# A change to a kernel

A Trainium2 kernel in raw Bass. Each change is traced through the code before it is run; then its result is given, and at the end why.

## The inputs

From the reference program:

~~~python
kernel_name = 'mk_decoder_preln_d1_seqx_r4_6ab490'
~~~

The reference program's inputs, by name, type and shape:

~~~text
x: float32 [8, 256, 512]
ctx_2048: float32 [8, 256, 512]
L0_attn_w_qkv: float32 [1536, 512]
L0_attn_w_out: float32 [512, 512]
L0_xattn_encoding: float32 [2, 1, 1, 512, 16]
L0_xattn_Wq: float32 [256, 256]
L0_xattn_bq: float32 [256]
L0_xattn_Wk: float32 [256, 256]
L0_xattn_bk: float32 [256]
L0_xattn_Wv: float32 [256, 256]
L0_xattn_bv: float32 [256]
L0_xattn_Wm: float32 [256, 256]
L0_xattn_bm: float32 [256]
L0_ffn_Wg: float32 [16, 512]
L0_ffn_W1: float32 [16, 352, 512]
L0_ffn_W3: float32 [16, 352, 512]
L0_ffn_W2: float32 [16, 512, 352]
L0_ffn_Ws1: float32 [704, 512]
L0_ffn_Ws3: float32 [704, 512]
L0_ffn_Ws2: float32 [512, 704]
~~~

## The kernel

This version passes the check below. Parts that the changes do not touch are left out, as marked.

~~~python
import numpy as np
import concourse.bass as bass
from concourse import mybir
from contextlib import ExitStack
P = 128
B, S, D = 8, 256, 512
T = B * S
NT = T // P
H = 16
G = 512
DC = D // P
HD = D // H
CH = S
CC = CH // P
XHD = CH // H
E, GR, EG = 16, 4, 4
# ... lines 17 to 19 left out
I = 352
IC = (I + P - 1) // P
IP = IC * P
I_ROWS = [min(P, I - c * P) for c in range(IC)]
EW = 2 * DC * I
WC = EW + IC * D
# ... lines 26 to 45 left out
AX = mybir.AxisListType
# ... lines 47 to 63 left out
def layer_norm(nc, name, x_sb, xn, ident, rows=None, source=None, before=lambda block: None, after=lambda block: None):
    with ExitStack() as ctx:
        sb = lambda n, s, d: ctx.enter_context(nc.sbuf_tensor(f"{name}_{n}", s, d))
        sem = lambda n: ctx.enter_context(nc.semaphore(f"{name}_{n}"))
# ... lines 68 to 72 left out
        pair = sb("pair", [P, 4, 2, D], F16)
# ... lines 74 to 87 left out
        def _(dve):
# ... lines 89 to 97 left out
            nc.vector.tensor_scalar(std[:, :], moments[:, :, 1], EPS, None, ALU.add).then_inc(moments_ready, 1)
# ... lines 99 to 105 left out
            def keep_rows(t):
                dve.wait_ge(low_ready, t + 1)
                nc.vector.tensor_copy(rows[:, t, :, :], pair[:, t % 4, :, :]).then_inc(row_kept, 1)
            normalise(0)
            normalise(1)
            for t in range(NT):
# ... lines 112 to 114 left out
                nc.vector.tensor_tensor(pair[:, t % 4, 1, :], norm[:, t % 4, :], pair[:, t % 4, 0, :],
                                        ALU.subtract).then_inc(low_ready, 1)
                if rows is not None and t:
                    keep_rows(t - 1)
            if rows is not None:
                keep_rows(NT - 1)
        @block.scalar
        def _(act):
# ... lines 123 to 129 left out
            for t in range(NT):
                act.wait_ge(norm_ready, t + 1)
                if t >= 4:
                    act.wait_ge(turn_ready, t - 3)
                    if rows is not None:
                        act.wait_ge(row_kept, t - 3)
                nc.scalar.activation(pair[:, t % 4, 0, :], norm[:, t % 4, :], ACT.Copy).then_inc(high_ready, 1)
# ... lines 137 to 141 left out
        def _(pe):
            for t in range(NT):
# ... lines 144 to 146 left out
                for h in range(2):
                    for c in range(DC):
                        last = nc.tensor.transpose(turned[:, t % 4, h, c, :],
                                                   pair[:, t % 4, h, c * P:(c + 1) * P], ident[:, :])
                last.then_inc(turn_ready, 1)
        after(block)
class WeightSplit:
# ... lines 154 to 167 left out
    def programs(self, block, jobs, arrived, done):
# ... lines 169 to 174 left out
        def _(act):
            for n, (_dram, raw, pair) in enumerate(jobs):
                act.wait_ge(loaded[n], arrived[n])
                nc.scalar.activation(pair[0], raw, ACT.Copy).then_inc(high_ready, 1)
        @block.gpsimd
        def _(pool):
            for n, (_dram, raw, pair) in enumerate(jobs):
                pool.wait_ge(high_ready, done + n + 1)
                nc.gpsimd.tensor_tensor(pair[1], raw, pair[0], ALU.subtract).then_inc(low_ready, 1)
def self_attention(nc, split, x_sb, ident, x_dram, wqkv_dram, wout_dram, slot_rows, slot_outs, cleared):
    SCALE = float(HD) ** -0.5
    with ExitStack() as ctx:
        sb = lambda n, s, d: ctx.enter_context(nc.sbuf_tensor(f"sa_{n}", s, d))
        pb = lambda n, s, d: ctx.enter_context(nc.psum_tensor(f"sa_{n}", s, d))
        sem = lambda n: ctx.enter_context(nc.semaphore(f"sa_{n}"))
# ... lines 190 to 206 left out
        qs = sb("qs", [P, H, G], F16)
        ks = sb("ks", [P, H, G], F16)
        v = sb("v", [P, 4, D], F32)
        ones = sb("ones", [P, HD], F32)
        mx = sb("mx", [P, 4, H], F32)
        nm = sb("nm", [P, 4, H], F16)
        nmf = sb("nmf", [P, 4, H], F32)
        mt = sb("mt", [H, G], F16)
        pt = sb("pt", [P, 4, 2, G], F32)
# ... lines 216 to 220 left out
        sc = pb("sc", [P, 4, G], F32)
# ... lines 222 to 225 left out
        spilled, stacked, maxed, score_done = sem("spilled"), sem("stacked"), sem("maxed"), sem("score_done")
        neg_ready, mt_done, mt_ready, row_loaded = sem("neg_ready"), sem("mt_done"), sem("mt_ready"), sem("row_loaded")
        st_done, exp_done, pv_done, norm_done = sem("st_done"), sem("exp_done"), sem("pv_done"), sem("norm_done")
        y_high, y_low, dve_chain = sem("y_high"), sem("y_low"), sem("dve_chain")
        UNITS, SCORES, PAIRS = 16, 24, 16
# ... lines 231 to 233 left out
        with nc.Block() as block:
# ... lines 235 to 252 left out
            def _(dve):
                nc.vector.memset(ks[PB:PR, :, :], 1.0).then_inc(made_f, 1)
        block = ctx.enter_context(nc.Block())
        @block.tensor
        def _(pe):
            with pe.Fori(0, T // G) as g:
# ... lines 259 to 268 left out
                for bb in range(2):
                    for hq in range(4):
                        for part in range(3):
                            if n >= 4:
                                pe.wait_ge(maxed, SCORES * g + n - 3)
                            bank = sc[:, n % 4, :]
# ... lines 275 to 279 left out
                            for k in range(heads):
                                h = 4 * hq + (2 * (part - 1) if part else 0) + k
                                last = nc.tensor.matmul(bank[:, k * keys:(k + 1) * keys],
                                                        qs[0:QB, h, q0:q0 + P],
                                                        ks[0:QB, h, bb * S:bb * S + keys],
                                                        start=False, stop=(k == heads - 1), skip_group_check=True)
                            last.then_inc(score_done, 1)
# ... lines 287 to 289 left out
                mtp = pv[0:H, 0:G // 2].bitcast(F16)
# ... lines 291 to 293 left out
                def transposed_scores(p):
                    hq, bb, jj = p // 4, p // 2 % 2, p % 2
                    if p >= 2:
                        pe.wait_ge(exp_done, PAIRS * g + p - 1)
                    for i in range(2):
                        h, bank = 4 * hq + 2 * jj + i, sc[:, 2 * (p % 2) + i, :]
                        k0 = bb * S
                        nc.tensor.matmul(bank[:, 0:3 * P], identb[:, :], maskt[:, :, :].rearrange("p a c -> p (a c)"),
                                         start=True, stop=False, skip_group_check=True)
                        nc.tensor.matmul(bank[:, 0:S], ks[0:PR, h, k0:k0 + P], qs[0:PR, h, k0:k0 + S],
                                         start=False, stop=False, skip_group_check=True)
                        last = nc.tensor.matmul(bank[:, S:S + P], ks[0:PR, h, k0 + P:k0 + S],
                                                qs[0:PR, h, k0 + P:k0 + S], start=False, stop=True,
                                                skip_group_check=True)
                    last.then_inc(st_done, 1)
                def values(qd):
                    hq, bb = qd // 2, qd % 2
                    pe.wait_ge(exp_done, PAIRS * g + 2 * qd + 2)
# ... lines 312 to 315 left out
                    for out, values_of in zip(weighed(hq), (True, False)):
                        for kt in range(2):
                            for j in range(4):
                                pr = pt[:, (2 * qd + j // 2) % 4, j % 2, :]
                                lhs = v[:, 2 * bb + kt, (4 * hq + j) * HD:(4 * hq + j + 1) * HD] if values_of \
                                    else ones[:, :]
                                cols = slice(bb * S, bb * S + S) if kt == 0 else slice(bb * S + P, bb * S + S)
                                last = nc.tensor.matmul(out[j * HD:(j + 1) * HD, cols], lhs,
                                                        pr[:, 0:S] if kt == 0 else pr[:, S:S + P],
                                                        start=(kt == 0), stop=(kt == 1), skip_group_check=True,
# ... lines 326 to 330 left out
                for qd in range(8):
                    for p in (2 * qd + 2, 2 * qd + 3):
                        if p < PAIRS:
                            transposed_scores(p)
                    values(qd)
# ... lines 336 to 339 left out
        def _(dve):
            dve.sem_inc(proj_free, 2)
            dve.sem_inc(norm_done, 1)
            with dve.Fori(0, T // G) as g:
# ... lines 344 to 352 left out
                for bb in range(2):
                    for hq in range(4):
                        for part in range(3):
                            dve.wait_ge(score_done, SCORES * g + n + 1)
                            if part == 0:
                                out, heads = mx[:, 2 * bb, 4 * hq:4 * hq + 4], 4
                            else:
                                h0 = 4 * hq + 2 * (part - 1)
                                out, heads = mx[:, 2 * bb + 1, h0:h0 + 2], 2
                            nc.vector.reduce_max(out, sc[:, n % 4, :].rearrange("p (h k) -> p h k", h=heads),
                                                 AX.X).then_inc(maxed, 1)
                            n += 1
                dve.wait_ge(maxed, SCORES * g + SCORES)
                link.then_wait(nc.vector.tensor_scalar(nmf[:, :, :], mx[:, :, :], -1.0, M_CLAMP, ALU.mult, ALU.min))
                nc.vector.tensor_scalar(nm[:, :, :], nmf[:, :, :], -M_CLAMP, None, ALU.max).then_inc(neg_ready, 1)
                for hq in range(4):
# ... lines 369 to 371 left out
                    values, sums = weighed(hq)
# ... lines 373 to 375 left out
                    nc.vector.tensor_tensor(yf[:, hq % 2, :], values, rden[:, :], ALU.mult).then_inc(norm_done, 1)
                for t in range(4):
                    dve.wait_ge(proj_done, UNITS * g + 12 + t + 1)
                    nc.vector.tensor_tensor(x_sb[:, 4 * g + t, :], proj[:, t % 2, :], x_sb[:, 4 * g + t, :],
                                            ALU.add).then_inc(proj_free, 1)
                assert link.n == DVE_LINKS
        @block.scalar
        def _(act):
            with act.Fori(0, T // G) as g:
# ... lines 385 to 388 left out
                nc.scalar.activation(mt[:, :], pv[0:H, 0:G // 2].bitcast(F16), ACT.Copy).then_inc(mt_ready, 1)
# ... lines 390 to 392 left out
                for p in range(PAIRS):
                    act.wait_ge(st_done, PAIRS * g + p + 1)
                    if p >= 4:
                        act.wait_ge(pv_done, 8 * g + p // 2 - 1)
                    nc.scalar.activation(pt[:, p % 4, :, 0:3 * P], sc[:, 2 * (p % 2):2 * (p % 2) + 2, 0:3 * P],
                                         ACT.Exp, scale=SCALE).then_inc(exp_done, 1)
# ... lines 399 to 410 left out
        def _(sp):
            with sp.Fori(0, T // G) as g:
                for side in range(2):
# ... lines 414 to 418 left out
                    tile, parts = (ks, (0, 1, 0)) if side else (qs, (0, 0, 1))
# ... lines 420 to 423 left out
                zero = lambda rows, z: sp.dma_start(
                    rows.rearrange("(a p) n -> p a n", p=P),
                    z.rearrange("p (o n) -> p o n", o=1).to_broadcast([P, rows.shape[0] // P, z.shape[1]])
# ... lines 427 to 432 left out
                sp.dma_start(qs[PB:PR, :, :], mt[:, :]).then_inc(row_loaded, 16)
def row_moments(nc, name, x_sb, mean, rstd, beside):
    with ExitStack() as ctx:
        sb = lambda n, s, d: ctx.enter_context(nc.sbuf_tensor(f"{name}_{n}", s, d))
        sem = lambda n: ctx.enter_context(nc.semaphore(f"{name}_{n}"))
# ... lines 438 to 444 left out
        def _(dve):
# ... lines 446 to 452 left out
            nc.vector.tensor_scalar(std[:, :], moments[:, :, 1], EPS, None, ALU.add).then_inc(moments_ready, 1)
            link(nc.vector.tensor_copy(mean[:, :], moments[:, :, 0]))
            dve.wait_ge(std_ready, 1)
            nc.vector.reciprocal(rstd[:, :], std[:, :])
        @block.scalar
        def _(act):
            act.wait_ge(moments_ready, 1)
            nc.scalar.activation(std[:, :], std[:, :], ACT.Sqrt).then_inc(std_ready, 1)
def cross_attention(nc, split, x_sb, ctx_dram, enc_dram, w_dram, b_dram, bv_dram, wm_dram, bm_dram, we_dram, we_pairs):
    SCALE = float(XHD) ** -0.5
    PAIRS, QUADS, GROUPS, SLOTS = H // 2, 16, 4, 3
# ... lines 464 to 471 stand in the diff
        for what, ahead, k in USERS:
            if 0 <= t + ahead < B:
                before[what, t + ahead, k] = len(before)
    with ExitStack() as ctx:
        sb = lambda n, s, d: ctx.enter_context(nc.sbuf_tensor(f"ca_{n}", s, d))
        pb = lambda n, s, d: ctx.enter_context(nc.psum_tensor(f"ca_{n}", s, d))
        sem = lambda n: ctx.enter_context(nc.semaphore(f"ca_{n}"))
# ... lines 479 to 499 left out
        bv = sb("bv", [P, H, XHD], F32)
# ... lines 501 to 504 left out
        qs = sb("qs", [P, SLOTS, PAIRS, G], F16)
        ks = sb("ks", [P, SLOTS, PAIRS, G], F16)
        va = sb("va", [P, 2, 4, H, 2 * XHD], F32)
        identh = sb("identh", [P, P], F16)
        mx = sb("mx", [P, GROUPS, 4, 4], F32)
# ... lines 510 to 512 left out
        pt = sb("pt", [P, 8, G], F32)
# ... lines 514 to 520 left out
        sc = pb("sc", [P, RING, G], F32)
        st = pb("st", [P, RING, G], F32)
# ... lines 523 to 528 left out
        spilled, stacked, maxed = sem("spilled"), sem("stacked"), sem("maxed")
        score_done, st_done = [sem(f"score_done{a}") for a in range(2)], [sem(f"st_done{a}") for a in range(2)]
        neg_ready = sem("neg_ready")
        row_loaded = [sem(f"row_loaded{g}") for g in range(GROUPS)]
        exp_done, pv_done, norm_done = sem("exp_done"), sem("pv_done"), sem("norm_done")
# ... lines 534 to 538 left out
        with nc.Block() as block:
# ... lines 540 to 558 left out
            def _(dve):
                one_pair = float(np.array([1, 1], np.float16).view(np.float32)[0])
                nc.vector.memset(ks[:, :, :, :].rearrange("p s h n -> p (s h n)").bitcast(F32), one_pair
# ... lines 562 to 565 left out
                nc.vector.tensor_scalar(sign[:, :], signi[:, :], 2.0, -1.0, ALU.mult, ALU.add).then_inc(made, 1)
# ... lines 567 to 574 left out
        def _(pe):
# ... lines 576 to 579 left out
            def project(u, e):
# ... lines 581 to 585 left out
                free("project", e, u)
# ... lines 587 to 589 left out
            def values(kt, c):
                free("values", c, kt)
                split_product(nc, proj[:, 0:CH], lambda a, k: cx[:, c % 2, a, k, kt * P:(kt + 1) * P],
                              lambda p, k: w[:, p, 2, k, :], CC).then_inc(filled, 1)
            def turn_maxima(g, c):
                pe.wait_ge(neg_ready, GROUPS * c + g + 1)
                free("maxima", c, g)
                mtp = proj[0:4, 0:G // 2].bitcast(F16)
                for t in range(4):
                    last = nc.tensor.transpose(mtp[:, t * P:(t + 1) * P], nm[:, g, t, :], identh[:, :])
                last.then_inc(filled, 1)
            def project_out(oc, b):
                pe.wait_ge(y_low, GROUPS * b + GROUPS)
# ... lines 603 to 628 stand in the diff
                    pe.wait_ge(emptied, before["values", b, 3] + 1)
                pe.wait_ge(exp_done, 4 * (QUADS * b + qd) + 4)
# ... lines 631 to 637 stand in the diff
                last.then_inc(pv_done, 1)
# ... lines 639 to 654 stand in the diff
                    if maxima and qd in (5, 9, 13):
                        turn_maxima(qd // 4 - 1, c)
                    if maxima and qd in (10, 11, 12, 14):
                        values((10, 11, 12, 14).index(qd), c)
                    if attend:
                        weigh_values(b, qd)
            turns(turn)
        @block.vector
        def _(dve):
# ... lines 664 to 668 left out
                normalise(j, 0)
            def swap(u, e):
                dve.wait_ge(emptied, before["project", e, u] + 1)
                if 4 * e + u >= 2:
                    dve.wait_ge(rotated, 4 * e + u - 1)
                nc.vector.memset(waited[:, u:u + 1], 0.0)
                nc.vector.stream_shuffle(rf[:, u % 2, :], tf[:, u, :], [i ^ 1 for i in range(32)]).then_inc(swapped, 1)
            def add(u, e):
# ... lines 677 to 685 stand in the diff
                return link(nc.vector.tensor_scalar(nmf[:, g, :, :], mx[:, g, :, :], -1.0, M_CLAMP, ALU.mult, ALU.min))
            def clamp(g, c, negated):
                dve.wait_ge(dve_chain, negated)
                nc.vector.tensor_scalar(nm[:, g, :, :], nmf[:, g, :, :], -M_CLAMP, None, ALU.max).then_inc(neg_ready, 1)
            def turn_weighed(hq, b):
                dve.wait_ge(pv_done, QUADS * b + 4 * hq + 4)
                nc.vector.transpose(turned[:, :, :].rearrange("p a b -> p (a b)"), pv[:, :]).then_inc(turned_out, 1)
            def invert(hq, b):
# ... lines 694 to 705 left out
            def keep_values(kt, c):
                dve.wait_ge(filled, before["values", c, kt] + 1)
                nc.vector.tensor_tensor(va[:, c % 2, kt, :, 0:XHD], proj[:, 0:CH].rearrange("p (h d) -> p h d", h=H),
                                        bv[:, :, :], ALU.add).then_inc(emptied, 1)
            def residual(oc, b):
                dve.wait_ge(filled, before["out", b, oc] + 1)
                nc.vector.scalar_tensor_tensor(x_sb[:, 2 * b + oc, :], proj[:, :], bm[:, oc:oc + 1],
                                               x_sb[:, 2 * b + oc, :], ALU.add, ALU.add).then_inc(emptied, 1)
            def turn(t, attend, maxima, projects, pairs, ends):
                b, c, e, f = t, t + 1, t + 2, t + 3
                for qd in range(QUADS):
                    g = qd // 4 - 1
                    weighed = qd % 4 == 0 and (attend if qd else ends)
                    grouped = qd % 4 == 0 and (maxima if qd else attend)
                    hq, of, to = (g, b, c) if qd else (3, b - 1, b)
                    if maxima:
                        maximum(c, qd, 0)
                    if weighed:
# ... lines 724 to 729 stand in the diff
                        keep_values((11, 12, 13, 15).index(qd), c)
                    if maxima:
                        maximum(c, qd, 1)
                    if grouped:
# ... lines 734 to 752 stand in the diff
                            normalise(j, f)
            turns(turn)
        @block.scalar
        def _(act):
            def split_piece(b, m):
                n = PIECES[m % NP][1]
                act.wait_ge(w_loaded[m % 3], 16 * (WP // 3 * b + m // 3 + 1))
                if WP // 2 * b + m // 2:
# ... lines 761 to 765 left out
            def c_high_part(f):
                act.wait_ge(c_loaded, 16 * f + 16)
                if f >= 2:
                    act.wait_ge(filled, before["values", f - 2, 3] + 1)
# ... lines 770 to 773 left out
            def out(u, e):
                act.wait_ge(filled, before["project", e, u] + 1)
# ... lines 776 to 778 left out
            def high_part(u, e):
                act.wait_ge(rotated, 4 * e + u + 1)
                if e:
                    act.wait_ge(spilled, 32 * (4 * (e - 1) + u + 1))
                nc.scalar.activation(qk[:, 0, u, :], tf[:, u, :], ACT.Copy).then_inc(high_ready, 1)
            def y_high_part(hq, b):
                act.wait_ge(norm_done, GROUPS * b + hq + 1)
                if b:
                    act.wait_ge(filled, before["out", b - 1, 1] + 1)
                nc.scalar.activation(yt[:, 0, hq, :], yf[:, hq % 2, :], ACT.Copy).then_inc(y_high, 1)
            def keep_maxima(g, c):
# ... lines 790 to 800 stand in the diff
                for qd in range(QUADS):
                    if attend:
                        exponent(b, qd, 0)
# ... lines 804 to 823 stand in the diff
                        split_piece(b, qd - FIRST_PIECE)
                if pairs:
                    c_high_part(f)
            turns(turn)
        @block.gpsimd
        def _(pool):
            def c_low_part(f):
                pool.wait_ge(c_high, f + 1)
# ... lines 832 to 839 left out
            def roll(u, e):
                pool.wait_ge(swapped, 4 * e + u + 1)
                nc.gpsimd.tensor_tensor(tf[:, u, :], tf[:, u, :], freq[:, 0, :], ALU.mult).then_inc(rolled, 1)
                nc.gpsimd.tensor_tensor(rf[:, u % 2, :], rf[:, u % 2, :], freq[:, 1, :], ALU.mult).then_inc(rolled, 1)
            def low_part(u, e):
                pool.wait_ge(high_ready, 4 * e + u + 1)
                nc.gpsimd.tensor_tensor(qk[:, 1, u, :], tf[:, u, :], qk[:, 0, u, :], ALU.subtract).then_inc(low_ready, 1)
            def y_low_part(hq, b):
                pool.wait_ge(y_high, GROUPS * b + hq + 1)
                nc.gpsimd.tensor_tensor(yt[:, 1, hq, :], yf[:, hq % 2, :], yt[:, 0, hq, :],
                                        ALU.subtract).then_inc(y_low, 1)
            def low_piece(b, m):
                n = PIECES[m % NP][1]
                pool.wait_ge(w_high, WP * b + m + 1)
                nc.gpsimd.tensor_tensor(wpair[:, m % 2, 1, 0:n], wraw[:, m % 3, 0:n], wpair[:, m % 2, 0, 0:n],
                                        ALU.subtract).then_inc(w_low, 1)
# ... lines 856 to 870 stand in the diff
                        low_piece(b, qd - FIRST_PIECE)
                if pairs:
                    c_low_part(f)
            turns(turn)
        @block.sync
        def _(sp):
            def load_context(f):
                sp.dma_start(rawc[:, :, :], ctx_dram[CC * f:CC * f + CC].rearrange("t p d -> p t d")
# ... lines 879 to 887 left out
            def spill(u, e):
                sp.wait_ge(low_ready, 4 * e + u + 1)
                if e:
                    sp.wait_ge(stacked, 16 * (12 * (e - 1) + 3 * u + 3))
                for part in range(2):
                    sp.dma_start(scratch[part, u], qk[:, part, u, :]).then_inc(spilled, 16)
            def stack(u, e):
                sp.wait_ge(spilled, 32 * (4 * e + u + 1))
                if e >= SLOTS and u == 0:
                    for a in range(2):
                        sp.wait_ge(st_done[a], 2 * QUADS * (e - SLOTS + 1))
                tile, parts = ((qs, (0, 0, 1)), (ks, (0, 1, 0)))[u // 2]
                for r, part in enumerate(parts):
                    low = 64 * (u % 2) + r * XHD
                    sp.dma_start(tile[low:low + XHD, e % SLOTS, :, :],
                                 scratch[part, u].rearrange("(h d) n -> d h n", d=XHD)).then_inc(stacked, 16)
            def load_rows(g, c):
                sp.wait_ge(emptied, before["maxima", c, g] + 1)
                for a in range(2):
                    sp.dma_start(qs[64 * a + ROWS:64 * a + ROWS + 1, c % SLOTS, 2 * g:2 * g + 2, :],
                                 mt[2 * a:2 * a + 2, g, :]).then_inc(row_loaded[g], 16)
            load_context(0)
            for m in range(3):
                load_piece(0, m)
            def turn(t, attend, maxima, projects, pairs, ends):
                b, c, e, f = t, t + 1, t + 2, t + 3
                for qd in range(QUADS):
# ... lines 915 to 928 stand in the diff
                        if WP * b + m + 3 < WP * B:
                            load_piece(b + (m + 3) // WP, (m + 3) % WP)
            turns(turn)
            for k in range(2):
                sp.wait_ge(w_stored[k], 16 * (WP // 2 * B))
class SharedExpert:
    ROUNDS = T // G
    HIDDEN = T // G * IC
    BY_POOL = 2 * IC
    def __init__(self, nc, ctx, name, expert, xn, we_dram, sems, turn, beside):
# ... lines 939 to 941 left out
        pb = lambda n, s, d: ctx.enter_context(nc.psum_tensor(f"{name}_{n}", s, d))
        pair = sb("pair", [P, 2, WC], F16)
        halves = [(0, EW), (EW, WC)]
        with nc.sbuf_tensor(f"{name}_raw", [P, WC], F32) as raw:
            beside([(we_dram[expert, :, a:b], raw[:, a:b], (pair[:, 0, a:b], pair[:, 1, a:b])) for a, b in halves])
        self.up = pair[:, :, 0:EW].rearrange("p h (c j i) -> p h c j i", c=DC, j=2)
        self.down = pair[:, :, EW:WC].rearrange("p h (c d) -> p h c d", c=IC)
# ... lines 949 to 972 left out
    def tensor(self, pe, between=lambda g: None):
# ... lines 974 to 976 left out
        def hidden(g):
            for c in range(IC):
                n, rows = g * IC + c, I_ROWS[c]
                pe.wait_ge(self.lin_done, self.units + n + 1)
                for j in range(2):
                    last = split_product(nc, self.ab[0:rows, n % 2, j, :],
                                         lambda a, d: self.up[:, a, d, j, c * P:c * P + rows],
# ... lines 984 to 998 left out
    def scalar(self, act):
        nc = self.nc
        for n in range(self.HIDDEN):
            g, c, rows, k = n // IC, n % IC, I_ROWS[n % IC], n % 2
# ... lines 1003 to 1005 left out
            nc.scalar.activation(self.gate[0:rows, k, :], self.ab[0:rows, k, 0, :], ACT.Silu)
            nc.scalar.activation(self.lin[0:rows, k, :], self.ab[0:rows, k, 1, :], ACT.Copy).then_inc(self.lin_done, 1)
# ... lines 1008 to 1010 left out
            nc.scalar.activation(self.ht[0:rows, g % 2, 0, c, :], self.hf[0:rows, k, :], ACT.Copy
                                 ).then_inc(self.h_high, 1)
    def product(self, engine, compute, n):
        rows, k = I_ROWS[n % IC], n % 2
# ... lines 1015 to 1017 left out
        compute.tensor_tensor(self.hf[0:rows, k, :], self.gate[0:rows, k, :], self.lin[0:rows, k, :],
                              ALU.mult).then_inc(self.pool_product if n < self.by_pool else self.dve_product, 1)
    def low_part(self, engine, compute, n):
        g, c, rows, k = n // IC, n % IC, I_ROWS[n % IC], n % 2
        engine.wait_ge(self.h_high, self.units + n + 1)
        compute.tensor_tensor(self.ht[0:rows, g % 2, 1, c, :], self.hf[0:rows, k, :],
                              self.ht[0:rows, g % 2, 0, c, :], ALU.subtract).then_inc(self.pool_low if n < self.by_pool else self.dve_low, 1)
    def add(self, dve, x_sb, tile):
        dve.wait_ge(self.y_done, self.tiles + tile + 1)
        self.nc.vector.tensor_tensor(x_sb[:, tile, :], self.yp[:, tile % 2, :], x_sb[:, tile, :],
                                     ALU.add).then_inc(self.added, 1)
def route_and_share(nc, split, sems, ident, x_sb, xn, rows, route, wg_dram, we_dram, slot_rows, cleared):
    with ExitStack() as ctx:
        sb = lambda n, s, d: ctx.enter_context(nc.sbuf_tensor(f"ro_{n}", s, d))
        pb = lambda n, s, d: ctx.enter_context(nc.psum_tensor(f"ro_{n}", s, d))
        sem = lambda n: ctx.enter_context(nc.semaphore(f"ro_{n}"))
# ... lines 1034 to 1036 left out
        normalise = lambda jobs: layer_norm(nc, "fx_ln", x_sb, xn, ident, rows=rows,
# ... lines 1038 to 1048 left out
        before = sb("before", [P, E, E], BF16)
# ... lines 1050 to 1057 left out
        ends = sb("ends", [P, E], F32)
# ... lines 1059 to 1072 left out
        def _(pool):
# ... lines 1074 to 1084 left out
            for n in range(shared.by_pool):
                shared.product(pool, nc.gpsimd, n)
                shared.low_part(pool, nc.gpsimd, n)
            pool.wait_ge(routed, 1)
            for t, k in sends:
                nc.gpsimd.indirect_dma_start(
                    out=slot_rows, out_offset=bass.IndirectOffsetOnAxis(ap=route["index"][:, t, k:k + 1], axis=0),
                    in_=rows[:, t, :, :].rearrange("p h d -> p (h d)"), in_offset=None).then_inc(sent, 16)
# ... lines 1093 to 1110 left out
        def _(dve):
# ... lines 1112 to 1115 left out
            step(nc.vector.reduce_max(col[:, :], logits[:, :, :], AX.X))
# ... lines 1117 to 1119 left out
            step(nc.vector.reduce_sum(col[:, :], s[:, :, :], AX.X))
            step(nc.vector.reciprocal(col[:, :], col[:, :]))
            step(nc.vector.tensor_tensor(s[:, :, :], s[:, :, :], bc, ALU.mult))
            step(nc.vector.reduce_max(gs[:, :, :], s[:, :, :].rearrange("p t (g e) -> p t g e", g=GR), AX.X))
            dve.wait_ge(made, 6)
            def ranks(v, n):
# ... lines 1126 to 1133 left out
                step(nc.vector.tensor_tensor(c4, c4, e4, ALU.add))
                step(nc.vector.reduce_sum(rank[:, :, 0:n], c4, AX.X))
# ... lines 1136 to 1140 left out
            step(nc.vector.tensor_scalar(gs[:, :, :], gs[:, :, :], -1.0, None, ALU.add))
            step(nc.vector.tensor_tensor(l4, l4, gb, ALU.add))
# ... lines 1143 to 1149 left out
            for t in range(NT):
                step(nc.vector.tensor_tensor(tile_base[:, t + 1, :], tile_base[:, t, :], totals[:, t, :], ALU.add))
            step(nc.vector.tensor_scalar(counts[:, :], tile_base[:, NT, :], float(P - 1), None, ALU.add))
# ... lines 1153 to 1155 left out
            step(nc.vector.tensor_tensor_scan(ends[:, :], ones[:, :], tiles[:, :], 0.0, ALU.mult, ALU.add))
            step(nc.vector.tensor_tensor(base[:, :], ends[:, :], tiles[:, :], ALU.subtract))
            step(nc.vector.tensor_scalar(base[:, :], base[:, :], float(P), 1.0, ALU.mult, ALU.add))
            step(nc.vector.tensor_tensor(slot1[:, :, :], places[:, 0, :, :], tile_base[:, 0:NT, :], ALU.add))
            step(nc.vector.tensor_tensor(slot1[:, :, :], slot1[:, :, :],
                                         base[:, :].rearrange("p (o e) -> p o e", o=1).to_broadcast([P, NT, E]), ALU.add))
# ... lines 1162 to 1165 left out
            step(nc.vector.tensor_scalar(route["index"][:, :, :], top[:, :, 0:TOPK], -1.0, None, ALU.add))
            nc.vector.memset(hit[:, :, :], 0.0).then_inc(routed, 1)
            for t in range(4):
                shared.add(dve, x_sb, t)
            dve.wait_ge(routed, 1)
            for k in range(TOPK):
# ... lines 1172 to 1174 left out
                step(nc.vector.reduce_sum(route["weight"][:, :, k], hit[:, :, :], AX.X))
            step(nc.vector.tensor_copy(route["ends"][:, :], ends[0:1, :]))
            step(nc.vector.tensor_tensor(
                passed[:, :, :], tile_no[:, :].rearrange("p (t o) -> p t o", o=1).to_broadcast([1, TILES, E]),
                ends[0:1, :].rearrange("p (o e) -> p o e", o=1).to_broadcast([1, TILES, E]), ALU.is_ge))
            step(nc.vector.reduce_sum(owner[:, :], passed[:, :, :], AX.X))
            step(nc.vector.tensor_scalar(owner[:, :], owner[:, :], float(E - 1), None, ALU.min))
            step(nc.vector.scalar_tensor_tensor(packed[:, 0:TILES - 2], owner[:, 2:TILES], float(OWNER),
                                                owner[:, 1:TILES - 1], ALU.mult, ALU.add))
            step(nc.vector.scalar_tensor_tensor(packed[:, 0:TILES - 2], packed[:, 0:TILES - 2], float(OWNER),
                                                owner[:, 0:TILES - 2], ALU.mult, ALU.add))
            step(nc.vector.tensor_copy(route["owners"][:, 0:TILES - 2], packed[:, 0:TILES - 2]))
            step(nc.vector.tensor_scalar(route["pairs"][:, :], ends[0:1, E - 1:E], 1.0, None, ALU.add))
            step(nc.vector.tensor_scalar(route["pairs"][:, :], route["pairs"][:, :], 1, None, ALU.arith_shift_right))
            for g in range(1, shared.ROUNDS):
                for n in range(g * IC + IC, min(g * IC + 2 * IC, shared.HIDDEN)):
                    shared.product(dve, nc.vector, n)
                    shared.low_part(dve, nc.vector, n)
                for t in range(4 * g, 4 * g + 4):
                    shared.add(dve, x_sb, t)
        @block.scalar
        def _(act):
            act.wait_ge(shifted, 1)
            nc.scalar.activation(s[:, :, :], lg[:, :, :], ACT.Exp).then_inc(exped, 1)
            shared.scalar(act)
def routed_experts(nc, ident, route, we_pairs, slot_rows, slot_outs, jobs):
    with ExitStack() as ctx:
        sb = lambda n, s, d: ctx.enter_context(nc.sbuf_tensor(f"re_{n}", s, d))
        pb = lambda n, s, d: ctx.enter_context(nc.psum_tensor(f"re_{n}", s, d))
        sem = lambda n: ctx.enter_context(nc.semaphore(f"re_{n}"))
# ... lines 1205 to 1226 left out
        def turns(engine):
            return engine.value_load(route["pairs"][0:1, 0:1], min_val=1, max_val=(TILES - 4) // 2)
        @block.sync
        def _(sp):
# ... lines 1231 to 1237 left out
            with sp.Fori(1, E // 2) as i:
                for k in range(2):
                    sp.wait_ge(w_loaded, 32 * i + 16 * k)
                    done = sp.value_load(route["ends"][0:1, bass.ds(2 * i + k - 2, 1)], min_val=0, max_val=TILES)
# ... lines 1242 to 1245 left out
        def _(pool):
            pool.wait_ge(jobs_loaded, 16 * len(jobs))
            for n, (_dram, raw, pair) in enumerate(jobs):
                nc.gpsimd.tensor_copy(pair[0], raw).then_inc(jobs_done, 1)
                pool.wait_ge(jobs_done, n + 1)
                nc.gpsimd.tensor_tensor(pair[1], raw, pair[0], ALU.subtract)
# ... lines 1252 to 1363 left out
def combine_and_share(nc, sems, x_sb, xn, route, we_dram, slot_outs, out_dram, routed):
    RING = 8
    with ExitStack() as ctx:
        sb = lambda n, s, d: ctx.enter_context(nc.sbuf_tensor(f"co_{n}", s, d))
        sem = lambda n: ctx.enter_context(nc.semaphore(f"co_{n}"))
        shared = SharedExpert(nc, ctx, "sh1", E + 1, xn, we_dram, sems, 1, routed)
        yg = sb("yg", [P, RING, D], F32)
        fetched = [sem(f"fetched{r}") for r in range(RING)]
# ... lines 1372 to 1375 left out
        def _(pool):
            for m, (t, k) in enumerate(fetches):
                if m >= RING:
                    pool.wait_ge(used, m - RING + 1)
                nc.gpsimd.indirect_dma_start(
                    out=yg[:, m % RING, :], out_offset=None, in_=slot_outs,
                    in_offset=bass.IndirectOffsetOnAxis(ap=route["index"][:, t, k:k + 1], axis=0)
                ).then_inc(fetched[m % RING], 16)
# ... lines 1384 to 1390 left out
        def _(dve):
            def combine(count):
                for m in order[:count]:
                    t, k = fetches[m]
                    dve.wait_ge(fetched[m % RING], 16 * (m // RING + 1))
                    nc.vector.scalar_tensor_tensor(x_sb[:, t, :], yg[:, m % RING, :], route["weight"][:, t, k:k + 1],
                                                   x_sb[:, t, :], ALU.mult, ALU.add).then_inc(used, 1)
                    dve.wait_ge(used, m + 1)
                del order[:count]
            order = list(range(len(fetches)))
            for g in range(shared.ROUNDS + 1):
                for n in range(g * IC, min(g * IC + IC, shared.HIDDEN)):
                    shared.product(dve, nc.vector, n)
                    combine(3)
                    shared.low_part(dve, nc.vector, n)
                    combine(3)
                if g >= 1:
                    for t in range(4 * g - 4, 4 * g):
                        dve.wait_ge(used, len(fetches) - len(order))
                        shared.add(dve, x_sb, t)
                        dve.wait_ge(shared.added, shared.tiles + t + 1)
            combine(len(order))
# ... lines 1413 to 1419 left out
def decoder_block(nc, a):
    with ExitStack() as ctx:
# ... lines 1422 to 1439 left out
        with ExitStack() as ffn:
# ... lines 1441 to 1443 left out
            route = {
                "index": sf("fx_index", [P, NT, TOPK], I32),
                "weight": sf("fx_weight", [P, NT, TOPK], F32),
                "owners": sf("fx_owners", [1, TILES], I32),
                "ends": sf("fx_ends", [1, E], I32),
                "pairs": sf("fx_pairs", [1, 1], I32),
            }
            with nc.sbuf_tensor("fx_rows", [P, NT, 2, D], F16) as rows:
                route_and_share(nc, split, sems, ident, x_sb, xn, rows, route, a["wg"], a["we"], slot_rows, cleared)
            combine_and_share(nc, sems, x_sb, xn, route, a["we"], slot_outs, a["out"],
                              lambda jobs: routed_experts(nc, ident, route, we_pairs, slot_rows, slot_outs, jobs))
def laid_out(inputs):
    get = lambda k: np.asarray(inputs[k])
    heads = lambda m: m.reshape(XHD, H, *m.shape[1:]).swapaxes(0, 1).reshape(CH, *m.shape[1:])
    pad = lambda m, axis: np.concatenate(
        [m, np.zeros([IP - I if n == axis else s for n, s in enumerate(m.shape)], m.dtype)], axis)
# ... lines 1460 to 1466 stand in the diff
    up = up.reshape(EA, 2, I, DC, P).transpose(0, 4, 3, 1, 2).reshape(EA, P, EW)
    w2s = get("L0_ffn_Ws2").T.reshape(SH, I, D)
    down = pad(np.concatenate([get("L0_ffn_W2").swapaxes(1, 2), w2s]), 1)
    down = down.reshape(EA, IC, P, D).transpose(0, 2, 1, 3).reshape(EA, P, IC * D)
    out = {
        "x": get("x").reshape(NT, P, D),
        "ctx": get("ctx_2048").reshape(NT, P, D),
        "wqkv": get("L0_attn_w_qkv").T,
# ... lines 1475 to 1496 left out
~~~

## The check

Each version is built for the chip and then run in the instruction-level simulator with its race detector on. The run must end, and the outputs must be finite and agree with the reference within bounds. A version can fail by a data race, a semaphore race, a deadlock, NaN or inf, wrong values, a read of memory that it has not written, or a refusal by the build. The simulator fills memory that was never written with NaN and refuses most reads of bytes that still belong to an earlier tile.

## Change 1, to the kernel above

~~~diff
--- before.py
+++ after.py
@@ -464,8 +464,8 @@
     RING, ROWS = 3, 3 * XHD
     FIRST_PIECE = 4
     WP = 2 * NP
-    USERS = (("project", 2, 0), ("maxima", 0, 3), ("project", 2, 1), ("out", -1, 0), ("out", -1, 1), ("maxima", 1, 0),
-             ("project", 2, 2), ("project", 2, 3), ("maxima", 1, 1), ("values", 1, 0), ("values", 1, 1),
+    USERS = (("project", 2, 0), ("project", 2, 1), ("out", -1, 0), ("out", -1, 1), ("maxima", 1, 0),
+             ("project", 2, 2), ("maxima", 0, 3), ("project", 2, 3), ("maxima", 1, 1), ("values", 1, 0), ("values", 1, 1),
              ("values", 1, 2), ("maxima", 1, 2), ("values", 1, 3))
     before = {}
     for t in range(-2, B + 1):
@@ -603,26 +603,25 @@
                 free("out", b, oc)
                 split_product(nc, proj[:, :], lambda a, k: wm[:, a, k, oc * P:(oc + 1) * P],
                               lambda p, k: yt[:, p, k, :], GROUPS).then_inc(filled, 1)
-            def scores(c, qd, jj):
-                n, pair, qt = 2 * (QUADS * c + qd) + jj, 2 * (qd // 4) + jj, qd % 4
-                if qd == 0 and jj == 0:
+            def score(c, qd, k):
+                m, pair, qt = 4 * (QUADS * c + qd) + k, 2 * (qd // 4) + k // 2, qd % 4
+                if qd == 0 and k == 0:
                     pe.wait_ge(stacked, 16 * 12 * (c + 1))
-                if n >= 1:
-                    pe.wait_ge(maxed, 2 * n - 1)
-                for a in range(2):
-                    rows = slice(64 * a, 64 * a + ROWS)
-                    nc.tensor.matmul(sc[:, (2 * n + a) % RING, :], qs[rows, c % SLOTS, pair, qt * P:(qt + 1) * P],
-                                     ks[rows, c % SLOTS, pair, :], start=True, stop=True).then_inc(score_done[a], 1)
-            def transposed_scores(b, qd, jj):
-                n, pair, kt = 2 * (QUADS * b + qd) + jj, 2 * (qd // 4) + jj, qd % 4
-                if kt == 0 and jj == 0:
+                if m >= RING:
+                    pe.wait_ge(maxed, m - RING + 1)
+                rows = slice(64 * (k % 2), 64 * (k % 2) + ROWS)
+                nc.tensor.matmul(sc[:, m % RING, :], qs[rows, c % SLOTS, pair, qt * P:(qt + 1) * P],
+                                 ks[rows, c % SLOTS, pair, :], start=True, stop=True).then_inc(score_done[k % 2], 1)
+            def transposed_score(b, qd, k):
+                m, pair, kt = 4 * (QUADS * b + qd) + k, 2 * (qd // 4) + k // 2, qd % 4
+                if kt == 0 and k == 0:
                     pe.wait_ge(row_loaded[qd // 4], 32 * (b + 1))
-                if n >= 1:
-                    pe.wait_ge(exp_done, 2 * n - 1)
-                for a in range(2):
-                    rows = slice(64 * a, 64 * a + ROWS + 1)
-                    nc.tensor.matmul(st[:, (2 * n + a) % RING, :], ks[rows, b % SLOTS, pair, kt * P:(kt + 1) * P],
-                                     qs[rows, b % SLOTS, pair, :], start=True, stop=True).then_inc(st_done[a], 1)
+                if m >= RING:
+                    pe.wait_ge(exp_done, m - RING + 1)
+                a = 1 - k % 2
+                rows = slice(64 * a, 64 * a + ROWS + 1)
+                nc.tensor.matmul(st[:, m % RING, :], ks[rows, b % SLOTS, pair, kt * P:(kt + 1) * P],
+                                 qs[rows, b % SLOTS, pair, :], start=True, stop=True).then_inc(st_done[a], 1)
             def weigh_values(b, qd):
                 hq, kt = qd // 4, qd % 4
                 if qd == 0:
@@ -631,7 +630,7 @@
                 if kt == 0 and GROUPS * b + hq:
                     pe.wait_ge(turned_out, GROUPS * b + hq)
                 for j in range(4):
-                    h = 2 * hq + j // 2 + PAIRS * (j % 2)
+                    h = 2 * hq + j // 2 + PAIRS * (1 - j % 2)
                     last = nc.tensor.matmul(pv[j * 32:(j + 1) * 32, :], va[:, b % 2, kt, h, :],
                                             pt[:, (4 * qd + j) % 8, :], start=(kt == 0),
                                             stop=(kt == 3), skip_group_check=True, tile_position=(0, j * 32))
@@ -639,16 +638,16 @@
             def turn(t, attend, maxima, projects, pairs, ends):
                 b, c, e = t, t + 1, t + 2
                 for qd in range(QUADS):
-                    for jj in range(2):
+                    for k in range(4):
                         if attend and qd + 1 < QUADS:
-                            transposed_scores(b, qd + 1, jj)
+                            transposed_score(b, qd + 1, k)
                         if maxima and qd + 1 == QUADS:
-                            transposed_scores(c, 0, jj)
+                            transposed_score(c, 0, k)
                         if maxima:
-                            scores(c, qd, jj)
+                            score(c, qd, k)
                     if projects and qd in (0, 2, 6, 8):
                         project((0, 2, 6, 8).index(qd), e)
-                    if attend and qd == 1:
+                    if attend and qd == 7:
                         turn_maxima(3, b)
                     if ends and qd in (3, 4):
                         project_out(qd - 3, b - 1)
@@ -677,9 +676,9 @@
                 dve.wait_ge(rolled, 2 * (4 * e + u) + 2)
                 nc.vector.tensor_tensor(tf[:, u, :], tf[:, u, :], rf[:, u % 2, :], ALU.add).then_inc(rotated, 1)
             def maximum(c, qd, k):
-                n, jj, a = 2 * (QUADS * c + qd) + k // 2, k // 2, k % 2
-                dve.wait_ge(score_done[a], n + 1)
-                nc.vector.reduce_max(mx[:, qd // 4, qd % 4, 2 * a + jj:2 * a + jj + 1], sc[:, (2 * n + a) % RING, :], AX.X
+                m, jj, a = 4 * (QUADS * c + qd) + k, k // 2, k % 2
+                dve.wait_ge(score_done[a], m // 2 + 1)
+                nc.vector.reduce_max(mx[:, qd // 4, qd % 4, 2 * a + jj:2 * a + jj + 1], sc[:, m % RING, :], AX.X
                                      ).then_inc(maxed, 1)
             def negate(g, c):
                 dve.wait_ge(maxed, 16 * (GROUPS * c + g + 1))
@@ -724,6 +723,8 @@
                         turn_weighed(hq, of)
                     if grouped:
                         negated = negate(hq, to)
+                    if projects and qd in (2, 4, 8, 10):
+                        swap((2, 4, 8, 10).index(qd), e)
                     if ends and qd in (4, 5):
                         residual(qd - 4, b - 1)
                     if maxima and qd in (11, 12, 13, 15):
@@ -734,19 +735,17 @@
                         clamp(hq, to, negated)
                     if weighed:
                         inverted = invert(hq, of)
-                    if projects and qd in (1, 3, 7, 9):
-                        swap((1, 3, 7, 9).index(qd), e)
                     if maxima:
                         maximum(c, qd, 2)
                     if weighed:
                         divided = divide(hq, of, inverted)
-                    if projects and qd in (2, 5, 8, 11):
-                        add((2, 5, 8, 11).index(qd), e)
+                    if projects and qd in (3, 6, 9, 11):
+                        add((3, 6, 9, 11).index(qd), e)
                     if maxima:
                         maximum(c, qd, 3)
                     if weighed:
                         turn_back(hq, of, divided)
-                    if pairs and qd == 10:
+                    if pairs and qd == 11:
                         if f >= 1:
                             dve.wait_ge(x_low, 2 * f)
                         for j in range(CC):
@@ -790,11 +789,11 @@
                 act.wait_ge(filled, before["maxima", c, g] + 1)
                 nc.scalar.activation(mt[:, g, :], proj[0:4, 0:G // 2].bitcast(F16), ACT.Copy).then_inc(emptied, 1)
             def exponent(b, qd, k):
-                n, a = 2 * (QUADS * b + qd) + k // 2, k % 2
-                act.wait_ge(st_done[a], n + 1)
+                m, a = 4 * (QUADS * b + qd) + k, 1 - k % 2
+                act.wait_ge(st_done[a], m // 2 + 1)
                 if QUADS * b + qd >= 2:
                     act.wait_ge(pv_done, QUADS * b + qd - 1)
-                nc.scalar.activation(pt[:, (4 * qd + k) % 8, :], st[:, (2 * n + a) % RING, :], ACT.Exp, scale=SCALE
+                nc.scalar.activation(pt[:, (4 * qd + k) % 8, :], st[:, m % RING, :], ACT.Exp, scale=SCALE
                                      ).then_inc(exp_done, 1)
             def turn(t, attend, maxima, projects, pairs, ends):
                 b, c, e, f = t, t + 1, t + 2, t + 3
@@ -804,20 +803,20 @@
                         exponent(b, qd, 1)
                     if projects and qd in (1, 3, 7, 9):
                         out((1, 3, 7, 9).index(qd), e)
-                    if attend and qd == 2:
+                    if attend and qd == 8:
                         keep_maxima(3, b)
                     if maxima and qd in (6, 10, 14):
                         keep_maxima(qd // 4 - 1, c)
                     if attend:
                         exponent(b, qd, 2)
                         exponent(b, qd, 3)
-                    if projects and qd in (3, 6, 9, 12):
-                        high_part(qd // 3 - 1, e)
-                    if ends and qd == 1:
+                    if projects and qd in (5, 7, 11, 12):
+                        high_part((5, 7, 11, 12).index(qd), e)
+                    if ends and qd == 2:
                         y_high_part(3, b - 1)
-                    if attend and qd in (5, 9, 13):
+                    if attend and qd in (6, 10, 14):
                         y_high_part(qd // 4 - 1, b)
-                    if pairs and qd == 11:
+                    if pairs and qd == 13:
                         for j in range(CC):
                             x_high_part(j, f)
                     if attend and qd >= FIRST_PIECE:
@@ -856,15 +855,15 @@
             def turn(t, attend, maxima, projects, pairs, ends):
                 b, e, f = t, t + 2, t + 3
                 for qd in range(QUADS):
-                    if projects and qd in (1, 3, 7, 9):
-                        roll((1, 3, 7, 9).index(qd), e)
-                    if projects and qd in (3, 6, 9, 12):
-                        low_part(qd // 3 - 1, e)
-                    if ends and qd == 1:
+                    if projects and qd in (2, 4, 8, 10):
+                        roll((2, 4, 8, 10).index(qd), e)
+                    if projects and qd in (5, 7, 11, 12):
+                        low_part((5, 7, 11, 12).index(qd), e)
+                    if ends and qd == 2:
                         y_low_part(3, b - 1)
-                    if attend and qd in (5, 9, 13):
+                    if attend and qd in (6, 10, 14):
                         y_low_part(qd // 4 - 1, b)
-                    if pairs and qd == 11:
+                    if pairs and qd == 13:
                         for j in range(CC):
                             x_low_part(j, f)
                     if attend and qd >= FIRST_PIECE:
@@ -915,14 +914,14 @@
                     if pairs and qd == 0:
                         sp.wait_ge(c_low, f)
                         load_context(f)
-                    if attend and qd == 2:
+                    if attend and qd == 8:
                         load_rows(3, b)
                     if maxima and qd in (6, 10, 14):
                         load_rows(qd // 4 - 1, c)
-                    if projects and qd in (4, 6, 10, 12):
-                        spill((4, 6, 10, 12).index(qd), e)
-                    if projects and qd in (5, 7, 11, 13):
-                        stack((5, 7, 11, 13).index(qd), e)
+                    if projects and qd in (7, 9, 13, 14):
+                        stack((7, 9, 13, 14).index(qd), e)
+                    if projects and qd in (6, 8, 12, 13):
+                        spill((6, 8, 12, 13).index(qd), e)
                     if attend and qd >= FIRST_PIECE:
                         m = qd - FIRST_PIECE
                         store_piece(b, m)
@@ -1460,7 +1459,7 @@
     wx = np.stack([heads(get(f"L0_xattn_W{s}")).T for s in "qkv"])
     bx = np.concatenate([heads(get(f"L0_xattn_b{s}")).reshape(CC, P) for s in "qk"]).T
     wm = np.zeros((4, P, CH), np.float32)
-    order = [2 * g + j // 2 + H // 2 * (j % 2) for g in range(4) for j in range(4)]
+    order = [2 * g + j // 2 + H // 2 * (1 - j % 2) for g in range(4) for j in range(4)]
     wm.reshape(4, 4, 2, XHD, CH)[:, :, 0] = heads(get("L0_xattn_Wm").T).reshape(H, XHD, CH)[order].reshape(4, 4, XHD, CH)
     both = lambda routed, shared: np.concatenate([routed, shared.reshape(SH, I, D)])
     up = np.stack([both(get(f"L0_ffn_W{n}"), get(f"L0_ffn_Ws{n}")) for n in (1, 3)], 1)
~~~

### Trace

1. Hunks in order.
- USERS: order of tenants of the one `proj` bank; changes the counts in `before`.
- PE `score`/`transposed_score`: one matmul per call; banks `sc[:, m % RING]`, `st[:, m % RING]`; waits on `maxed`, `exp_done`; `a = 1 - k % 2` on the st side.
- `weigh_values`: head `h` for slot j swapped.
- PE turn: k interleave; `turn_maxima(3, b)` from qd 1 to 7.
- DVE: `maximum` indices; `swap` to 2, 4, 8, 10; `add` to 3, 6, 9, 11; `normalise` to 11.
- ACT: `exponent` indices; `keep_maxima(3)` to 8, `high_part` to 5, 7, 11, 12, `y_high_part` to 2, 6, 10, 14, `x_high_part` to 13.
- Pool: the matching rolls and low parts.
- SP: `load_rows(3)` to 8, stack to 7, 9, 13, 14, spill to 6, 8, 12, 13, stack now written first.
- Host: `order` for wm.

2. USERS against PE order. PE fills `proj` as project0 (qd 0), project1 (2), out0 (3), out1 (4), maxima c,0 (5), project2 (6), maxima b,3 (7), project3 (8), maxima c,1 (9), values 0, 1, 2 (10, 11, 12), maxima c,2 (13), values 3 (14). The new tuple reads exactly so. At t=-1, `("maxima", 0, 3)` has t+ahead=-1 and is dropped, as `attend` is false there.

3. Score ring. m=0,1,2 write banks 0,1,2; m=3 writes bank 0 after `maxed >= 1`, which is `maximum` 0. Middle: m=100 uses bank 1, waits 98, so maximum 97 (bank 1) is done. Last: m=511 waits 509, maximum 508; both are bank 1. m and m-3 use different row tiles, which the Trainium skill says may not write one bank at once; the `maxed` wait with its DVE read stands between them. DVE reads a bank other than the one PE may write.

4. `score_done[a] >= m // 2 + 1`: for quad Q, k=0,1 need 2Q+1 and k=2,3 need 2Q+2 on their own semaphore; each semaphore gets two increments a quad. The counts agree.

5. The st side. k=0 gives a=1, k=1 gives a=0. `exponent` uses the same `1 - k % 2` and 2Q+1, 2Q+1, 2Q+2, 2Q+2. Bank m%3 is freed by `exp_done >= m-2`. Across batches, `transposed_score(c, 0, k)` has m=64c+k, which follows 64b+63 without a gap.

6. Do the heads still match? Slot k of pt holds pair 2hq+k//2, half 1-k%2, so head pair+8(1-k%2). `weigh_values` takes `PAIRS * (1 - j % 2)`, PAIRS=8, and host `order` has `H // 2 * (1 - j % 2)`, also 8. The pv partition block j, its sums from the same va columns, and the wm rows move together. mx columns `2 * a + jj` feed `mt[2 * a:2 * a + 2]` to rows of half a, untouched by the swap.

7. PE against ACT: can the k=3 wait lock? At PE qd, k=3 needs `exponent(b, qd+1, 0)`, so ACT must finish its qd block. That exponent needs `pv_done` 16b+qd, met by weigh_values qd-1, already issued. ACT's qd items need PE fills of qd-1: out 1,3,7,9 after project 0,2,6,8; keep_maxima 6,8,10,14 after 5,7,9,13. So nothing points forward. At qd 15, the exponent of c needs pv_done 16c-1, weigh 14 of b; ACT's `c_high_part` needs values 3, filled at 14.

8. PE against DVE: k=3 of scores needs maximum(qd,0), hence DVE through qd-1. DVE residual 4,5 needs out 3,4; keep_values 11,12,13,15 needs 10,11,12,14; turn_weighed at 4 needs weigh 3. PE's own waits on `proj`: project2 at 6 needs keep_maxima(0) at ACT 6; maxima b,3 at 7 needs out(2) at ACT 7; project3 at 8 needs keep_maxima(3) at ACT 8; maxima c,0 at 5 needs residual 1 at DVE 5. Each of these sits behind score loops whose supplies are already issued.

9. Rotary chain. u=0: out ACT 1, swap DVE 2, roll Pool 2, add DVE 3, high and low 5, spill 6, stack 7. u=1: 3, 4, 4, 6, 7, 8, 9. u=2: 7, 8, 8, 9, 11, 12, 13. u=3: 9, 10, 10, 11, 12, 13, 14. `rf[:, u % 2]`: swap 2 at qd 8 waits `rotated >= 4e+1`, given by add 0 at qd 3; swap 3 waits add 1 at 6. At qd 4 and 8 swap sits between negate and clamp; it touches rf, tf and `waited`, none of which they use.

10. SP order at 13: stack(2) stands before spill(3), after spill(2) at 12. So `spilled >= 32 * (4e + u + 1)` counts only spills already issued, every one in full; spill(3) cannot fill the count early. Stacks end at 14; the next turn's `stacked >= 192(c+1)` is met. `stack` at u=0 waits st_done[a] >= 32t, all batches below t, which frees slot (t+2)%3 of its transposed reads; its scores ran a turn earlier still.

11. Row 3 maxima, delayed most. clamp(3,b) at DVE qd 0, transpose PE 7, keep ACT 8, load SP 8. Consumer: `row_loaded[3] >= 32(b+1)` before transposed quad 12, at PE qd 11. Does SP reach qd 8 without PE 11? SP 7 needs store_piece(3), from Pool 7, from ACT 7, whose high_part(1) needs add at DVE 6; all below PE 8. SP 8's spill(1) needs Pool 7. Closed. nm[:, 3] is next rewritten at qd 0 of the following turn, after DVE waits on later scores; the skill has MATMULs complete in program order. mt[:, 3] rewritten at ACT 8 follows the prior turn's row_loaded[3] wait, through st_done and the exponents.

12. Weight pieces. ACT 15 (m=11) needs the store of m=9, SP 13, behind spill(3) from Pool 12, from ACT 12, from add at DVE 11, from roll at Pool 10. It also needs Pool 13's low_piece, after x_low_part, after ACT 13's x_high_part, after normalise at DVE 11. No cycle.

13. Output parts. y_low(3,b-1) at Pool 2 precedes project_out at PE 3; Pool 2's roll(0) first needs swap at DVE 2, behind PE 2, and out at ACT 1, behind PE 0. y_high_part(0,b) at ACT 6 waits `filled` of out 1 of b-1, PE 4. yf half 1 is next written for hq 1 around DVE 8, half 0 for hq 2 around 12. The waits inside `divide` and `turn_back` are left out; the printed order leaves room for them. `x_high_part` stays after project3 at PE 8.

14. Weighing. No cycle, count mismatch or head mismatch appears. The riskiest access is the per-matmul reuse of three banks by alternating row tiles, closed by `pe.wait_ge(maxed, m - RING + 1)` and its `exp_done` twin. The remaining risk is in unseen waits of `free`, `out` and `divide`. Forecast: the version should pass.

Verdict before the run: it passes the check (chance of passing: 86 in 100).

### Result

The version passed the check. It also gave the right result on a Trainium2 chip.

## Why change 1 passed

A near version failed with a semaphore race:

~~~text
SemaphoreRace: SP (I-10131) waits for semaphore $158 ca_spilled >= 96, which can be met by SP (I-10125) (incremented it to 80), SP (I-10126) (incremented it to 96) and also by SP (I-10128) (incremented it to 112), SP (I-10129) (incremented it to 128): on hardware the wait may pass after either.
~~~

From that version to this one:

~~~diff
--- before.py
+++ after.py
@@ -919,8 +919,8 @@
                     if maxima and qd in (6, 10, 14):
                         load_rows(qd // 4 - 1, c)
+                    if projects and qd in (7, 9, 13, 14):
+                        stack((7, 9, 13, 14).index(qd), e)
                     if projects and qd in (6, 8, 12, 13):
                         spill((6, 8, 12, 13).index(qd), e)
-                    if projects and qd in (7, 9, 13, 14):
-                        stack((7, 9, 13, 14).index(qd), e)
                     if attend and qd >= FIRST_PIECE:
                         m = qd - FIRST_PIECE
~~~

The place most easily broken is SP's turn at `qd` 13. There `stack((7, 9, 13, 14).index(qd), e)` gives `stack(2)` and `spill((6, 8, 12, 13).index(qd), e)` gives `spill(3)`. For e=0, `stack(2)` waits for `spilled` at 32·(0+2+1) = 96. This version issues the stack first, so at that wait only spills 0 to 2 have been issued. Their six DMAs, 16 each, sum to 96, so the wait needs all of them.

The near version has the two `if` statements reversed. `spill(3)` is then in flight before the wait, and its increments, to 112 and 128 in the message, can fill the count while part of `spill(2)` is outstanding. The message names exactly this: `ca_spilled >= 96`, met by 80 and 96 "and also by" 112 and 128.

The rule is in the Trainium skill's DMA page: two DMAs in flight on one semaphore can satisfy a wait before the earlier has landed, and sharing a queue does not order a DMA after an earlier DMA's writes. `stack(2)` could then read stale `scratch`. The near version's behaviour on a chip is not run.

In the kernel before the change, spills at 4, 6, 10, 12 and stacks at 5, 7, 11, 13 never shared a `qd`, and each stack preceded the next spill, so the statement order did not matter.

The trace in hindsight. Step 10 decided it: it found `stack(2)` "before spill(3)" at `qd` 13 and that "spill(3) cannot fill the count early", which is what the near version's message shows from the other side.

Step 11's `store_piece` dependence and step 12's "needs the store of m=9" rest on left-out bodies, as do the waits inside `free` and the waits of `divide` and `turn_back` in steps 8 and 13. The pass shows that those unseen waits neither deadlock nor race in the checked run. The chip's right result is separate evidence and covers the runs made there.

To carry over. When a reschedule puts two DMA steps that share one counting semaphore into the same loop slot, check that the later DMAs start only after the wait for the earlier DMAs, or only after the increments that this wait counts.
